# A change to a kernel

A Trainium2 kernel in raw Bass. Each change is traced through the code before it is run; then its result is given, and at the end why.

## The inputs

From the reference program:

~~~python
kernel_name = 'mk_conv_preact_d2_conv_nchw256_r2_5adcac'
_drawn_inputs = setup_inputs
def setup_inputs(seed: int=0):
    np.random.seed(seed)
    _w = jnp.asarray
    def _rec_inputs():
        import jax
        import jax.numpy as jnp
        _gk = jax.random.key(seed)
        x = -0.0003929 + 0.9999 * jax.random.normal(jax.random.fold_in(_gk, 1), (16, 128, 32, 32), jnp.float32)
        return x
    x = _rec_inputs()
    def _L0_conv_setup():
        import jax, jax.numpy as jnp
        import numpy as np
        from jax import lax
        BN_EPS = 1e-05
        key = jax.random.key(seed)
        ks = jax.random.split(key, 4)
        B, C1, H, W = (16, 128, 32, 32)
        E, C2, K = (4, 128, 3)
        x = jax.random.normal(ks[0], (B, C1, H, W), dtype=jnp.float32)
        w_route = jax.random.normal(ks[1], (E, C1), dtype=jnp.float32) * 0.02
        b_route = jnp.zeros((E,), dtype=jnp.float32)
        w_experts = jax.random.normal(ks[2], (E, C2, C1, K, K), dtype=jnp.float32) * 0.02
        bn_gamma = jnp.ones((C2,), dtype=jnp.float32)
        bn_beta = jnp.zeros((C2,), dtype=jnp.float32)
        bn_mean = jnp.zeros((C2,), dtype=jnp.float32)
        bn_var = jnp.ones((C2,), dtype=jnp.float32)
        return {'x': x, 'w_route': w_route, 'b_route': b_route, 'w_experts': w_experts, 'bn_gamma': bn_gamma, 'bn_beta': bn_beta, 'bn_mean': bn_mean, 'bn_var': bn_var}
    _L0_conv_all = _L0_conv_setup()
    _L0_conv_in = {k: v for k, v in _L0_conv_all.items() if k in ('w_route', 'b_route', 'w_experts', 'bn_gamma', 'bn_beta', 'bn_mean', 'bn_var')}
    del _L0_conv_all
    def _L1_conv_setup():
        import jax, jax.numpy as jnp
        import numpy as np
        key = jax.random.key(seed)
        kx, kw = jax.random.split(key)
        x = jax.random.normal(kx, (32, 128, 56, 56), dtype=jnp.float32)
        W = jax.random.normal(kw, (128, 128, 3, 3), dtype=jnp.float32)
        return {'x': x, 'W': W}
    _L1_conv_all = _L1_conv_setup()
    _L1_conv_in = {k: v for k, v in _L1_conv_all.items() if k in ('W',)}
    del _L1_conv_all
    return {'x': x, 'L0_conv_w_route': _L0_conv_in['w_route'], 'L0_conv_b_route': _L0_conv_in['b_route'], 'L0_conv_w_experts': _L0_conv_in['w_experts'], 'L0_conv_bn_gamma': _L0_conv_in['bn_gamma'], 'L0_conv_bn_beta': _L0_conv_in['bn_beta'], 'L0_conv_bn_mean': _L0_conv_in['bn_mean'], 'L0_conv_bn_var': _L0_conv_in['bn_var'], 'L1_conv_W': _L1_conv_in['W']}
def setup_inputs(seed=0):
    import zlib
    import numpy as np
    out = dict(_drawn_inputs(seed))
    spreads = {'L0_conv_b_route': (0.0, 0.381),
     'L0_conv_bn_gamma': (1.0, 0.2),
     'L0_conv_bn_beta': (0.0, 0.1),
     'L0_conv_bn_mean': (0.0, 0.1),
     'L0_conv_bn_var': (1.0, 0.2)}
    factors = {'L0_conv_w_route': 52.774}
    for name, (base, spread) in spreads.items():
        noise = np.random.default_rng([zlib.crc32(name.encode()), seed]).standard_normal(out[name].shape)
        drawn = base * np.exp(spread * noise) if base else spread * noise
        out[name] = jnp.asarray(drawn.astype(out[name].dtype))
    for name, factor in factors.items():
        out[name] = (out[name] * factor).astype(out[name].dtype)
    return out
~~~

## The kernel

This version passes the check below. Parts that the changes do not touch are left out, as marked.

~~~python
from contextlib import ExitStack
import numpy as np
import concourse.bass as bass
from concourse import mybir
F32 = mybir.dt.float32
F16 = mybir.dt.float16
I32 = mybir.dt.int32
ALU = mybir.AluOpType
ACT = mybir.ActivationFunctionType
B, C, H, W = 16, 128, 32, 32
E, K = 4, 3
HW = H * W
GSIZE = 4
PH = H + 2
KCO = K * C
BANK = 512
GN_EPS = 1e-5
BN_EPS = 1e-5
ACT_SCALE = 256.0
ROOT_HW = 32.0
TILES, TROWS = H // 4, 4
# ... lines 22 to 27 left out
DIRECT_PARTS = ((G1, (1,)), (G1, (0, 2)), (G0, (0, 1, 2)), (G2, (0, 1, 2)))
TAP_ORDER = (4, 3, 5, 1, 0, 2, 7, 6, 8)
MID, IN = 0, 1
LAG = 3
CHAINS = B + LAG
# ... lines 33 to 39 stand in the diff
    out_v = out.rearrange("b c h w -> b c (h w)")
    we_v = w_experts.rearrange("p k e x o -> p k e (x o)")
    x_quarters = x.rearrange("b c (s h) w -> b s c (h w)", s=QUARTERS)
    ws_v = w_sign.rearrange("p y x o -> p (y x o)")
    with ExitStack() as ctx:
        def sb(name, shape, dt=F32):
            return ctx.enter_context(nc.sbuf_tensor(name, shape, dt))
        def psum(name, shape):
            return ctx.enter_context(nc.psum_tensor(name, shape, F32))
        def sem(name):
            return ctx.enter_context(nc.semaphore(name))
        X = sb("X", [C, B * HW])
        we = sb("we", [C, E, K, KCO])
        U = [sb(f"U{p}", [C, K, KCO]) for p in range(RING)]
        UM = [sb(f"UM{p}", [C, 4, KCO]) for p in range(2)]
        even = sb("even", [C, 2, KCO])
        xn = [sb(f"xn{p}", [C, PH, W]) for p in range(RING)]
        e_rows = sb("e_rows", [C, TILES, TROWS, W])
# ... lines 58 to 80 left out
        bn_full = sb("bn_full", [C, 1])
        bn_mscale = sb("bn_mscale", [C, 1])
        bn_shift = sb("bn_shift", [C, 1])
        bn_direct = sb("bn_direct", [C, 1])
# ... lines 85 to 92 stand in the diff
        var = sb("var", [C, CHAINS, 2])
        dev = sb("dev", [C, B])
        dev2 = sb("dev2", [C, CHAINS, 2])
        spread = sb("spread", [C, CHAINS, 2])
        ve = sb("ve", [C, CHAINS, 2])
        rstd = sb("rstd", [C, CHAINS, 2])
        nbias = sb("nbias", [C, CHAINS, 2])
        ysum = sb("ysum", [C, B])
        zr = sb("zr", [C, B])
        pooled = sb("pooled", [C, B, E])
        th = sb("th", [C, B, E])
        route = sb("route", [C, B, E])
        pb = psum("pb", [C, TILES, 2, W])
        pa = psum("pa", [C, TILES, 2, W])
# ... lines 107 to 109 left out
        ps = psum("ps", [C, BANK])
# ... lines 111 to 115 left out
        zeroed = sem("zeroed")
# ... lines 117 to 122 left out
        route_prm_ready = sem("route_prm_ready")
        ws_ready = sem("ws_ready")
        parts_ready = sem("parts_ready")
        agg_ready = sem("agg_ready")
        nm_in_ready = sem("nm_in_ready")
        nm_mid_ready = sem("nm_mid_ready")
        var_in_ready = sem("var_in_ready")
        var_mid_ready = sem("var_mid_ready")
        gnm_ready = sem("gnm_ready")
        dev_ready = sem("dev_ready")
        dev2_ready = sem("dev2_ready")
        spread_ready = sem("spread_ready")
        gvar_ready = sem("gvar_ready")
        ve_ready = sem("ve_ready")
        rstd_ready = sem("rstd_ready")
        nbias_mid_ready = sem("nbias_mid_ready")
        nbias_in_ready = sem("nbias_in_ready")
        zr_ready = sem("zr_ready")
        pooled_ready = sem("pooled_ready")
# ... lines 142 to 148 stand in the diff
        kernel_ready = sem("kernel_ready")
        e_ready = sem("e_ready")
        f_ready = sem("f_ready")
        v_ready = sem("v_ready")
        direct_ready = sem("direct_ready")
        m_ready = sem("m_ready")
        minus_ready = sem("minus_ready")
        sums_ready = sem("sums_ready")
        outer_ready = sem("outer_ready")
# ... lines 158 to 163 stand in the diff
        lo_ready = sem("lo_ready")
        conv_ready = sem("conv_ready")
        evacuated = sem("evacuated")
        h_stored = [sem(f"h_stored{i}") for i in range(B - LATE)]
        out_added = [sem("out_added0"), sem("out_added1")]
# ... lines 169 to 175 stand in the diff
            n = HW // QUARTERS
            return img(0)[:, q * n:(q + 1) * n]
        def flat(ap):
            return ap.rearrange("p a b -> p (a b)")
        def flat3(ap):
            return ap.rearrange("p t k w -> p (t k w)")
        def wait(eng, s, n):
            if n > 0:
                eng.wait_ge(s, n)
# ... lines 185 to 190 left out
        def kernel_part(u, part):
            g, taps = DIRECT_PARTS[part]
            row = u[:, g, :].rearrange("p (k n) -> p k n", k=K)
            return row[:, taps[0]:taps[-1] + 1:max(taps[-1] - taps[0], 2) if len(taps) == 2 else 1, :]
        def direct_bank(i):
            return (pc, pd)[i + 2 - ND]
        def cols(c):
            return (IN if c < LAG else MID), (2 if c < B else 1)
        def small_bank(c):
            return pc[:, c - 1, :] if c in (1, 2) else ps[:]
        def gnm(c, a, b):
            return small_bank(c)[:, 2 * c + a:2 * c + b]
        def gvar(c, a, b):
            return small_bank(c)[:, 64 + 2 * c + a:64 + 2 * c + b]
        def logits(c):
            return small_bank(c)[:, 128 + E * c:128 + E * (c + 1)]
        def dma_added_before(i):
            return sum(1 for j in range(i % 2, i, 2) if j not in DVE_RESIDUAL)
        def h_before(i):
            return sum(1 for j in DVE_RESIDUAL if j < i)
        def wait_h(eng, i):
            if i == B - 1:
                eng.wait_ge(h_ready, h_before(i) + 2)
            elif i in DVE_RESIDUAL:
                eng.wait_ge(h_ready, h_before(i) + 1)
            else:
# ... lines 217 to 222 stand in the diff
            if i == B - 1:
                return ((BANK, BANK + BANK // 2), (0, BANK), (BANK + BANK // 2, HW))
            return ((0, BANK), (BANK, HW))
        def conv_psum(first, last):
            bank = first // BANK
            if last - first < BANK and last == HW:
# ... lines 229 to 234 left out
        def _(sp):
            def load(i):
                sp.dma_start(img(i), x_v[i, :, :]).then_inc(x_loaded[i], 16)
            def load_row(slot, row):
                sp.dma_start(we[:, :, slot, :], we_v[:, row, :, :]).then_inc(we_loaded[slot], 16)
# ... lines 240 to 265 left out
        def _(pool):
# ... lines 267 to 271 left out
            def residual(i):
                pool.wait_ge(silu_ready, silus(i))
                g.dma_start(img(i), flat3(y[i % 2][:]), accum_op=ALU.add).then_inc(added[i % 2], 16)
# ... lines 275 to 300 left out
        def _(pe):
            mm_ = nc.tensor.matmul
            def warm(products):
                for n in range(products):
                    mm_(pd[:, 0, 0:C], ones[:], ones[:], start=True, stop=True)
            def group_means(c):
                a, b = cols(c)
                if b > IN:
                    pe.wait_ge(nm_in_ready, c + 1)
                if a == MID:
                    pe.wait_ge(nm_mid_ready, c - LAG + 1)
                if c > 2:
                    wait(pe, nbias_mid_ready, c - LAG)
                    pe.wait_ge(nbias_in_ready, min(c, B))
                    pe.wait_ge(dev_ready, min(c, B))
                    pe.wait_ge(th_ready, min(c, B))
                mm_(gnm(c, a, b), gsum[:], nm[:, c, a:b], start=True, stop=True).then_inc(gnm_ready, 1)
            def group_vars(c):
                a, b = cols(c)
                pe.wait_ge(spread_ready, columns_to(c))
                mm_(gvar(c, a, b), gmat[:], spread[:, c, a:b], start=True, stop=True).then_inc(gvar_ready, 1)
            def route_logits(i):
                pe.wait_ge(pooled_ready, i + 1)
                mm_(logits(i), ones[:], pooled[:, i, :], start=True, stop=True).then_inc(logits_ready, 1)
            def direct_part(i, part, half):
# ... lines 326 to 332 stand in the diff
                for kx in taps:
                    c0, c1 = reach(kx, 0, W, W)
                    mm = mm_(rows[:, r0 - half * (H // 2):r1 - half * (H // 2), c0:c1],
                             U[i % RING][:, slot, kx * C:(kx + 1) * C],
                             xn[i % RING][:, r0 + ky:r1 + ky, c0 + kx - 1:c1 + kx - 1],
                             start=(part == 0), stop=(last and kx == taps[-1]))
# ... lines 339 to 346 left out
            def minus_points(t):
                r = rank(t)
                pe.wait_ge(v_ready, 5 * r + 2)
                wait(pe, minus_ready, r)
# ... lines 351 to 362 left out
            def end_points(t):
                r = rank(t)
                pe.wait_ge(v_ready, 5 * r + 5)
                wait(pe, y_ready, 4 * r)
# ... lines 367 to 369 left out
            def product(i, part, tap, first, last):
                ky, kx = tap // K, tap % K
                r0, r1 = reach(ky, first // W, last // W, H)
                c0, c1 = reach(kx, 0, W, W)
                rows = conv_psum(first, last).rearrange("p (h w) -> p h w", w=W)
                mm = mm_(rows[:, r0 - first // W:r1 - first // W, c0:c1], ws[:, tap * C:(tap + 1) * C],
                         (hi, lo)[part][i % 2][:, r0 + ky - 1:r1 + ky - 1, c0 + kx - 1:c1 + kx - 1],
# ... lines 377 to 398 stand in the diff
                    if part == 0 and (first, last) == three:
                        pe.wait_ge(sums_ready, 2 * (B - ND))
                    for tap in TAP_ORDER:
                        product(i, part, tap, first, last)
            pe.wait_ge(zeroed, 2)
# ... lines 404 to 416 stand in the diff
            direct_part(0, 2, 0)
            group_means(2)
            direct_part(0, 2, 1)
            group_vars(2)
# ... lines 421 to 423 left out
            for t in range(1, B + 1):
                c = t + LAG - 1
                if t < B:
# ... lines 427 to 432 left out
                    if t == 1:
                        group_vars(c)
                    end_points(t)
                if t == 1:
# ... lines 437 to 454 stand in the diff
            activation = nc.scalar.activation
            def mean_in(i):
                act.wait_ge(x_loaded[i], 16)
                wait(act, nm_in_ready, i)
                activation(junk["mean"][:], img(i), ACT.Identity, scale=-1.0 / (HW * ROOT_HW),
                           accum_out=nm[:, i, IN:IN + 1]).then_inc(nm_in_ready, 1)
            def var_in(i):
                act.wait_ge(nm_in_ready, i + 1)
                wait(act, var_in_ready, i)
                activation(junk["var"][:], img(i), ACT.Square, bias=nm[:, i, IN:IN + 1], scale=1.0 / ROOT_HW,
                           accum_out=var[:, i, IN:IN + 1]).then_inc(var_in_ready, 1)
            def mean_mid(i):
                c = i + LAG
                act.wait_ge(silu_ready, silus(i))
                activation(nm[:, c, MID:MID + 1], ysum[:, i:i + 1], ACT.Identity, bias=nm[:, i, IN:IN + 1],
                           scale=-1.0 / (HW * ROOT_HW)).then_inc(nm_mid_ready, 1)
            def var_mid(i):
                c = i + LAG
                wait_h(act, i)
                act.wait_ge(nm_mid_ready, i + 1)
# ... lines 475 to 499 stand in the diff
                activation(ve[:, c, a:b], gvar(c, a, b), ACT.Identity, bias=epsilon[:, 0:1],
                           scale=1.0 / ACT_SCALE ** 2).then_inc(ve_ready, 1)
            def bias(c, k):
                act.wait_ge(rstd_ready, c + 1)
                activation(nbias[:, c, k:k + 1], gnm(c, k, k + 1), ACT.Copy,
# ... lines 505 to 510 stand in the diff
                if i - RING >= ND:
                    act.wait_ge(v_ready, 5 * (rank(i - RING) + 1))
                elif i - RING >= 0:
                    act.wait_ge(direct_ready, 2 * (i - RING + 1))
                normalise_rows(i, 0, H)
            def normalise_rows(i, first, last):
                act.wait_ge(nbias_in_ready, i + 1)
                activation(xn[i % RING][:, 1 + first:1 + last, :],
                           img(i).rearrange("p (h w) -> p h w", h=H)[:, first:last, :], ACT.Identity,
                           bias=nbias[:, i, IN:IN + 1], scale=rstd[:, i, IN:IN + 1]).then_inc(xn_ready, 1)
            def routing(i):
                act.wait_ge(logits_ready, i + 1)
                activation(th[:, i, :], logits(i), ACT.Tanh, scale=0.5).then_inc(th_ready, 1)
                act.wait_ge(th_ready, i + 1)
                activation(route[:, i, :], th[:, i, :], ACT.Copy, bias=0.5, scale=0.5).then_inc(route_ready, 1)
            def mix(i):
                act.wait_ge(route_ready, i + 1)
                if i - RING >= ND:
                    act.wait_ge(m_ready, 3 * (rank(i - RING) + 1))
                elif i - RING >= 0:
                    act.wait_ge(direct_ready, 2 * (i - RING + 1))
                for g in range(K):
                    act.wait_ge(we_loaded[g], 16)
                activation(flat(U[i % RING][:]), flat(we[:, 0, :, :]), ACT.Copy,
                           scale=route[:, i, 0:1]).then_inc(mix_first, 1)
            def mix_first_part(i, part):
                act.wait_ge(route_ready, i + 1)
                act.wait_ge(we_loaded[DIRECT_PARTS[part][0]], 16)
                activation(kernel_part(U[i % RING], part), kernel_part(we[:, 0, :, :], part), ACT.Copy,
                           scale=route[:, i, 0:1]).then_inc(mix_first, 1)
            def sign_weights():
                act.wait_ge(ws_loaded, 16)
                activation(ws[:], ws_raw[:], ACT.Sign).then_inc(ws_ready, 1)
            def copy_minus(t):
                r = rank(t)
                act.wait_ge(m_ready, 3 * r + 1)
                wait(act, sums_ready, 2 * r)
                activation(minus[:], flat3(pb[:]), ACT.Copy).then_inc(minus_ready, 1)
            def silu(i):
                if i == 0:
                    act.wait_ge(bn_ready, 5)
                if i < ND:
                    act.wait_ge(direct_ready, 2 * (i + 1))
                    activation(flat3(y[i % 2][:]), flat(direct_bank(i)[:]), ACT.Silu, bias=bn_shift[:, 0:1],
                               scale=bn_direct[:, 0:1], accum_out=ysum[:, i:i + 1]).then_inc(silu_ready, 1)
                elif i < B - 1:
                    act.wait_ge(y_ready, 4 * (rank(i) + 1))
                    activation(flat3(y[i % 2][:]), flat3(y[i % 2][:]), ACT.Silu, bias=bn_shift[:, 0:1],
                               scale=bn_tiles[:, 0:1], accum_out=ysum[:, i:i + 1]).then_inc(silu_ready, 1)
                else:
# ... lines 561 to 574 stand in the diff
            def split_hn(i):
                c = i + LAG
                wait(act, lo_ready, i)
                activation(hn[:], img(i), ACT.Identity, bias=nbias[:, c, MID:MID + 1],
                           scale=rstd[:, c, MID:MID + 1]).then_inc(hn_ready, 1)
            def evacuate(i):
# ... lines 581 to 583 left out
                activation(ev[i % 2][:], flat(pc[:]), ACT.Copy, scale=1.0 / ACT_SCALE).then_inc(evacuated, 1)
            for q in (1, 3):
                act.dma_start(quarter(q), x_quarters[0, q, :, :]).then_inc(x_quarter_loaded[q], 16)
            act.wait_ge(zeroed, 1)
            activation(warm_out[:], nhalf[:, 0:1], ACT.Silu)
            act.wait_ge(zeroed, 3 + RING)
# ... lines 590 to 608 stand in the diff
            var_in(2)
# ... lines 610 to 615 stand in the diff
            routing(2)
# ... lines 617 to 632 stand in the diff
                    evacuate(t - 2)
                bias(c, MID)
                split_hi(t - 1)
                if c < B:
                    bias(c, IN)
# ... lines 638 to 645 left out
                    mean_in(c + 1)
                if c < B:
                    routing(c)
# ... lines 649 to 655 stand in the diff
            split_hn(B - 1)
        @block.vector
        def _(dve):
            v = nc.vector
            def group_matrix():
# ... lines 661 to 664 left out
                v.scalar_tensor_tensor(out=gsum[:], in0=gdist[:], scalar=0.0, in1=gge[:], op0=ALU.is_le,
                                       op1=ALU.mult).then_inc(gmat_ready, 1)
                dve.wait_ge(gmat_ready, 1)
                v.tensor_scalar(gmat[:], gsum[:], 1.0 / ROOT_HW, None, ALU.mult).then_inc(gmat_ready, 1)
            def parameters():
                dve.wait_ge(prm_loaded, 16)
                v.tensor_scalar(bn_ve[:], prm[:, P_VAR:P_VAR + 1], BN_EPS, None, ALU.add).then_inc(bn_ve_ready, 1)
                v.tensor_scalar(bshare[:], prm[:, P_BROUTE:P_BROUTE + E], 1.0 / C, None, ALU.mult) \
# ... lines 673 to 713 stand in the diff
                if e == 1:
                    dve.wait_ge(mix_first, firsts_before(i) + 1)
                else:
                    dve.wait_ge(mixed, mixes_before(i) + e - 1)
                v.scalar_tensor_tensor(out=flat(U[i % RING][:]), in0=flat(we[:, e, :, :]), scalar=route[:, i, e:e + 1],
                                       in1=flat(U[i % RING][:]), op0=ALU.mult, op1=ALU.add).then_inc(mixed, 1)
            def even_rows(i):
# ... lines 721 to 723 left out
                dve.wait_ge(mixed, mixes_before(i + 1))
                v.tensor_tensor(even[:, 0, :], u[:, G0, :], u[:, G2, :], ALU.add).then_inc(even_ready, 1)
                v.scalar_tensor_tensor(out=even[:, 1, :], in0=u[:, G2, :], scalar=4.0, in1=u[:, G0, :],
                                       op0=ALU.mult, op1=ALU.add).then_inc(even_ready, 1)
            def kernel_rows(i, sign):
                if i < ND or i >= B:
                    return
                u, um, r = U[i % RING], UM[i % 2], rank(i)
                first = M1 if sign < 0 else P1
                dve.wait_ge(even_ready, 2 * r + 1)
                v.tensor_tensor(um[:, first, :], even[:, 0, :], u[:, G1, :], ALU.subtract if sign < 0 else ALU.add) \
                 .then_inc(kernel_ready, 1)
# ... lines 736 to 749 stand in the diff
                if i < ND or i >= B:
                    return
                r, vi = rank(i), V[i % 2]
                dve.wait_ge(e_ready, r + 1)
                v.tensor_tensor(vi[:, :, M1, :], e_rows[:, :, 2, :], e_rows[:, :, 1, :], ALU.subtract) \
                 .then_inc(v_ready, 1)
                dve.wait_ge(f_ready, r + 1)
                v.scalar_tensor_tensor(out=vi[:, :, M2, :], in0=f_rows[:, :, 0, :], scalar=-2.0,
                                       in1=f_rows[:, :, 1, :], op0=ALU.mult, op1=ALU.add).then_inc(v_ready, 1)
                v.tensor_tensor(vi[:, :, P1, :], e_rows[:, :, 2, :], e_rows[:, :, 1, :], ALU.add) \
                 .then_inc(v_ready, 1)
                v.scalar_tensor_tensor(out=vi[:, :, P2, :], in0=f_rows[:, :, 0, :], scalar=2.0,
                                       in1=f_rows[:, :, 1, :], op0=ALU.mult, op1=ALU.add).then_inc(v_ready, 1)
# ... lines 763 to 771 left out
            def inverse_inner(t):
# ... lines 773 to 784 left out
                v.scalar_tensor_tensor(out=yt[:, :, 1, :], in0=diffs[:, :, 1, :], scalar=-0.5, in1=diffs[:, :, 0, :],
                                       op0=ALU.mult, op1=ALU.add).then_inc(y_ready, 1)
                v.tensor_tensor(yt[:, :, 2, :], sums[:, :, 0, :], sums[:, :, 1, :], ALU.subtract).then_inc(y_ready, 1)
            def inverse_outer(t):
# ... lines 789 to 791 left out
                for a, b in ((0, TILES // 2), (TILES // 2, TILES)) if t == B - 1 else ((0, TILES),):
                    for k, row, scale in ((0, 0, K_ZERO), (1, 3, K_INF)):
                        v.scalar_tensor_tensor(out=yt[:, a:b, row, :], in0=pe_[:, a:b, k, :], scalar=scale,
                                               in1=outer[:, a:b, k, :], op0=ALU.mult, op1=ALU.add) \
                         .then_inc(y_ready, 1)
            def residual(i):
                dve.wait_ge(silu_ready, silus(i))
                v.tensor_tensor(img(i), flat3(y[i % 2][:]), img(i), ALU.add).then_inc(h_ready, 1)
# ... lines 800 to 816 stand in the diff
            def output_part(i, n):
                first, last = out_parts(i)[n]
                dve.wait_ge(conv_ready, 2 * i + 1 + n)
                part = img(i)[:, first:last]
                v.scalar_tensor_tensor(out=part, in0=conv_psum(first, last), scalar=1.0 / ACT_SCALE, in1=part,
                                       op0=ALU.mult, op1=ALU.add).then_inc(out_ready, 1)
            group_matrix()
# ... lines 824 to 866 stand in the diff
                mix(t + 1, 3)
                even_rows(t + 1)
                kernel_rows(t + 1, -1)
# ... lines 870 to 895 left out
~~~

## The check

Each version is built for the chip and then run in the instruction-level simulator with its race detector on. The run must end, and the outputs must be finite and agree with the reference within bounds. A version can fail by a data race, a semaphore race, a deadlock, NaN or inf, wrong values, a read of memory that it has not written, or a refusal by the build. The simulator fills memory that was never written with NaN and refuses most reads of bytes that still belong to an earlier tile.

## Change 1, to the kernel above

~~~diff
--- before.py
+++ after.py
@@ -33,7 +33,7 @@
 LATE = 2
 RING = 3
 QUARTERS = 4
-WARM = (7, 3)
+WARM = (9, 2, 4, 8)
 P_GAMMA, P_BETA, P_MEAN, P_VAR, P_WROUTE, P_BROUTE, P_COLS = 0, 1, 2, 3, 4, 8, 12
 def build(nc, x, w_experts, w_sign, params, out):
     x_v = x.rearrange("b c h w -> b c (h w)")
@@ -85,8 +85,13 @@
         bn_tiles = sb("bn_tiles", [C, 1])
         bshare = sb("bshare", [C, E])
         wroute = sb("wroute", [C, E])
-        parts = {i: sb(f"parts{i}", [C, n, 6]) for i, n in ((0, QUARTERS), (1, 2), (B - 1, 2))}
-        agg = {i: sb(f"agg{i}", [C, 2]) for i in (0, 1, B - 1)}
+        parts = {i: sb(f"parts{i}", [C, n, 6]) for i, n in ((0, QUARTERS), (1, 2))}
+        agg = {i: sb(f"agg{i}", [C, 2]) for i in (0, 1)}
+        first_dev = sb("first_dev", [C, E])
+        last_nm = sb("last_nm", [C, 1])
+        last_ysum = sb("last_ysum", [C, 1])
+        last_var = sb("last_var", [C, 1])
+        last_spread = sb("last_spread", [C, 1])
         junk = {n: sb(f"junk_{n}", [C, HW]) for n in ("mean", "var", "mid")}
         warm_out = sb("warm_out", [C, 1])
         nm = sb("nm", [C, CHAINS, 2])
@@ -142,7 +147,9 @@
         logits_ready = sem("logits_ready")
         th_ready = sem("th_ready")
         route_ready = sem("route_ready")
+        first_dev_ready = sem("first_dev_ready")
         xn_ready = sem("xn_ready")
+        xn_low_ready = sem("xn_low_ready")
         mix_first = sem("mix_first")
         mixed = sem("mixed")
         even_ready = sem("even_ready")
@@ -158,6 +165,8 @@
         y_ready = sem("y_ready")
         silu_ready = sem("silu_ready")
         added = [sem("added0"), sem("added1")]
+        last_nm_ready = sem("last_nm_ready")
+        last_spread_ready = sem("last_spread_ready")
         h_ready = sem("h_ready")
         hi_ready = sem("hi_ready")
         hn_ready = sem("hn_ready")
@@ -169,7 +178,7 @@
         out_ready = sem("out_ready")
         stored = sem("stored")
         ND = 1
-        DVE_RESIDUAL = (0, B - 2, B - 1)
+        DVE_RESIDUAL = (0, B - 1)
         def img(i):
             return X[:, i * HW:(i + 1) * HW]
         def quarter(q):
@@ -217,6 +226,8 @@
                 eng.wait_ge(added[i % 2], 16 * (dma_added_before(i) + 1))
         def silus(i):
             return i + 1 + (i == B - 1)
+        def his(i):
+            return i + 2 + (i == B - 1)
         def columns_to(c):
             return sum(cols(k)[1] - cols(k)[0] for k in range(c + 1))
         def out_parts(i):
@@ -326,7 +337,9 @@
                 slot, taps = DIRECT_PARTS[part]
                 ky = {G0: 0, G1: 1, G2: 2}[slot]
                 last = part == len(DIRECT_PARTS) - 1
-                pe.wait_ge(xn_ready, 1 if i == part == half == 0 else i + 2)
+                pe.wait_ge(xn_ready, i + 1)
+                if i == 0 and half == 1:
+                    pe.wait_ge(xn_low_ready, 1)
                 pe.wait_ge(mixed, mixes_before(i) + (E - 1) * (part + 1))
                 r0, r1 = reach(ky, half * (H // 2), (half + 1) * (H // 2), H)
                 rows = direct_bank(i)[:, half, :].rearrange("p (h w) -> p h w", w=W)
@@ -377,22 +390,24 @@
                          start=(part == 0 and tap == TAP_ORDER[0]), stop=(part == 1 and tap == TAP_ORDER[-1]))
                 if part == 1 and tap == TAP_ORDER[-1]:
                     mm.then_inc(conv_ready, 1)
-            def sign_half(i, part, half):
-                if half == 0:
-                    pe.wait_ge((hi_ready, lo_ready)[part], i + 1)
-                    if part == 0:
+            def sign_half(i, part, half, taps=TAP_ORDER):
+                if part == 0:
+                    pe.wait_ge(hi_ready, 1 if i == half == 0 else his(i))
+                    if half == 0:
                         wait(pe, evacuated, min(i, B - LATE))
-                for tap in TAP_ORDER:
+                else:
+                    pe.wait_ge(lo_ready, i + 1)
+                for tap in taps:
                     product(i, part, tap, half * BANK, (half + 1) * BANK)
             def sign_conv_last():
                 i = B - 1
                 one, two, three = out_parts(i)
                 for part, (first, last) in ((0, two), (0, one), (1, one), (1, two), (0, three), (1, three)):
                     if part == 0 and (first, last) == two:
-                        pe.wait_ge(hi_ready, B)
+                        pe.wait_ge(hi_ready, his(i) - 1)
                         pe.wait_ge(out_ready, 1)
                     if part == 0 and (first, last) == one:
-                        pe.wait_ge(hi_ready, B + 1)
+                        pe.wait_ge(hi_ready, his(i))
                         pe.wait_ge(out_ready, 2)
                     if part == 1 and (first, last) == one:
                         pe.wait_ge(lo_ready, B)
@@ -404,13 +419,15 @@
             warm(WARM[0])
             pe.wait_ge(gmat_ready, 2)
             group_means(0)
+            warm(WARM[1])
             group_vars(0)
+            warm(WARM[2])
+            group_means(1)
             route_logits(0)
-            group_means(1)
-            group_vars(1)
-            warm(WARM[1])
+            warm(WARM[3])
             direct_part(0, 0, 0)
             direct_part(0, 0, 1)
+            group_vars(1)
             direct_part(0, 1, 0)
             route_logits(1)
             direct_part(0, 1, 1)
@@ -437,18 +454,22 @@
                     pe.wait_ge(ws_ready, 1)
                 if t == B:
                     sign_conv_last()
+                elif t == B - 1:
+                    sign_half(t - 1, 0, 0)
+                    sign_half(t - 1, 0, 1, TAP_ORDER[:5])
+                    group_means(c + 1)
+                    sign_half(t - 1, 0, 1, TAP_ORDER[5:])
+                    sign_half(t - 1, 1, 0, TAP_ORDER[:5])
+                    group_vars(c + 1)
+                    sign_half(t - 1, 1, 0, TAP_ORDER[5:])
+                    sign_half(t - 1, 1, 1)
                 else:
                     sign_half(t - 1, 0, 0)
                     sign_half(t - 1, 0, 1)
                     if c < B:
                         route_logits(c)
-                    if t == B - 1:
-                        group_means(c + 1)
                     sign_half(t - 1, 1, 0)
-                    if t < B - 1:
-                        group_means(c + 1)
-                    else:
-                        group_vars(c + 1)
+                    group_means(c + 1)
                     sign_half(t - 1, 1, 1)
         @block.scalar
         def _(act):
@@ -475,25 +496,62 @@
                 wait(act, var_mid_ready, i)
                 activation(junk["mid"][:], img(i), ACT.Square, bias=nm[:, c, MID:MID + 1], scale=1.0 / ROOT_HW,
                            accum_out=var[:, c, MID:MID + 1]).then_inc(var_mid_ready, 1)
-            def deviations(c):
+            def last_mean():
+                i, c = B - 1, CHAINS - 1
+                act.wait_ge(silu_ready, silus(i) - 1)
+                activation(last_nm[:], ysum[:, i:i + 1], ACT.Identity, bias=nm[:, i, IN:IN + 1],
+                           scale=-1.0 / (HW * ROOT_HW)).then_inc(last_nm_ready, 1)
+                act.wait_ge(silu_ready, silus(i))
+                act.wait_ge(last_nm_ready, 1)
+                activation(nm[:, c, MID:MID + 1], last_ysum[:], ACT.Identity, bias=last_nm[:, 0:1],
+                           scale=-1.0 / (HW * ROOT_HW)).then_inc(nm_mid_ready, 1)
+            def last_variance():
+                i, c = B - 1, CHAINS - 1
+                act.wait_ge(nm_mid_ready, i + 1)
+                for half in range(2):
+                    act.wait_ge(h_ready, h_before(i) + half + 1)
+                    wait(act, var_mid_ready, i + half)
+                    activation(junk["mid"][:, 0:BANK], img(i)[:, half * BANK:(half + 1) * BANK], ACT.Square,
+                               bias=nm[:, c, MID:MID + 1], scale=1.0 / ROOT_HW,
+                               accum_out=(var[:, c, MID:MID + 1], last_var[:])[half]).then_inc(var_mid_ready, 1)
+                    if half == 0:
+                        squares(c)
+                        act.wait_ge(dev2_ready, columns_to(c))
+                        act.wait_ge(var_mid_ready, i + 1)
+                        activation(last_spread[:], dev2[:, c, MID:MID + 1], ACT.Identity, bias=var[:, c, MID:MID + 1],
+                                   scale=float(HW)).then_inc(last_spread_ready, 1)
+                act.wait_ge(last_spread_ready, 1)
+                act.wait_ge(var_mid_ready, i + 2)
+                activation(spread[:, c, MID:MID + 1], last_spread[:], ACT.Identity,
+                           bias=last_var[:, 0:1]).then_inc(spread_ready, 1)
+            def squares(c):
                 a, b = cols(c)
                 act.wait_ge(gnm_ready, c + 1)
                 if b > IN:
                     act.wait_ge(nm_in_ready, c + 1)
-                    act.wait_ge(var_in_ready, c + 1)
                 if a == MID:
                     act.wait_ge(nm_mid_ready, c - LAG + 1)
-                    act.wait_ge(var_mid_ready, c - LAG + 1)
                 for k in range(a, b):
                     activation(dev2[:, c, k:k + 1], gnm(c, k, k + 1), ACT.Square, bias=nm[:, c, k:k + 1],
                                scale=-1.0 / ROOT_HW).then_inc(dev2_ready, 1)
-                if b > IN:
+            def add_variance(c, k):
+                a, b = cols(c)
+                act.wait_ge(dev2_ready, columns_to(c) - (b - 1 - k))
+                if k == IN:
+                    act.wait_ge(var_in_ready, c + 1)
+                else:
+                    act.wait_ge(var_mid_ready, c - LAG + 1)
+                activation(spread[:, c, k:k + 1], dev2[:, c, k:k + 1], ACT.Identity, bias=var[:, c, k:k + 1],
+                           scale=float(HW)).then_inc(spread_ready, 1)
+            def deviation(c):
+                if c < B:
                     activation(dev[:, c:c + 1], gnm(c, IN, IN + 1), ACT.Identity, bias=nm[:, c, IN:IN + 1],
                                scale=-1.0 / ROOT_HW).then_inc(dev_ready, 1)
-                for k in range(a, b):
-                    act.wait_ge(dev2_ready, columns_to(c) - (b - 1 - k))
-                    activation(spread[:, c, k:k + 1], dev2[:, c, k:k + 1], ACT.Identity, bias=var[:, c, k:k + 1],
-                               scale=float(HW)).then_inc(spread_ready, 1)
+            def deviations(c):
+                squares(c)
+                for k in range(*cols(c)):
+                    add_variance(c, k)
+                deviation(c)
             def variance(c):
                 a, b = cols(c)
                 act.wait_ge(gvar_ready, c + 1)
@@ -505,6 +563,7 @@
                            scale=rstd[:, c, k:k + 1]).then_inc((nbias_mid_ready, nbias_in_ready)[k], 1)
             def pooled_plane(i):
                 act.wait_ge(dev_ready, i + 1)
+                act.wait_ge(rstd_ready, i + 1)
                 activation(zr[:, i:i + 1], dev[:, i:i + 1], ACT.Copy, scale=rstd[:, i, IN:IN + 1]) \
                     .then_inc(zr_ready, 1)
             def normalise(i):
@@ -561,14 +620,14 @@
                     for half in range(2):
                         act.wait_ge(y_ready, 4 * rank(i) + 4 + 2 * half)
                         part = flat3(y[i % 2][:, half * (TILES // 2):(half + 1) * (TILES // 2), :, :])
-                        activation(part, part, ACT.Silu, bias=bn_shift[:, 0:1], scale=bn_tiles[:, 0:1]) \
-                            .then_inc(silu_ready, 1)
+                        activation(part, part, ACT.Silu, bias=bn_shift[:, 0:1], scale=bn_tiles[:, 0:1],
+                                   accum_out=(ysum[:, i:i + 1], last_ysum[:])[half]).then_inc(silu_ready, 1)
             def split_hi(i):
                 c = i + LAG
                 act.wait_ge(nbias_mid_ready, i + 1)
                 if i >= 2:
                     act.wait_ge(conv_ready, 2 * (i - 1))
-                for first, last in ((0, H // 2 + 1), (H // 2 + 1, H)) if i == B - 1 else ((0, H),):
+                for first, last in ((0, H // 2 + 1), (H // 2 + 1, H)) if i in (0, B - 1) else ((0, H),):
                     activation(hi[i % 2][:, first:last, :], img(i).rearrange("p (h w) -> p h w", h=H)[:, first:last, :],
                                ACT.Identity, bias=nbias[:, c, MID:MID + 1], scale=rstd[:, c, MID:MID + 1]) \
                         .then_inc(hi_ready, 1)
@@ -590,19 +649,17 @@
             deviations(0)
             variance(0)
             bias(0, IN)
-            pooled_plane(0)
             normalise_rows(0, 0, H // 2 + 1)
             routing(0)
             mix_first_part(0, 0)
+            mix_first_part(0, 1)
             deviations(1)
-            mix_first_part(0, 1)
-            normalise_rows(0, H // 2 + 1, H)
+            mix_first_part(0, 2)
             variance(1)
-            mix_first_part(0, 2)
             bias(1, IN)
             pooled_plane(1)
+            mix_first_part(0, 3)
             normalise(1)
-            mix_first_part(0, 3)
             routing(1)
             mix(1)
             mean_in(2)
@@ -610,6 +667,7 @@
             deviations(2)
             mean_in(3)
             variance(2)
+            var_in(3)
             bias(2, IN)
             pooled_plane(2)
             normalise(2)
@@ -617,16 +675,18 @@
             mix(2)
             silu(0)
             mean_mid(0)
-            var_in(3)
+            squares(LAG)
+            add_variance(LAG, IN)
+            deviation(LAG)
+            sign_weights()
+            var_mid(0)
+            add_variance(LAG, MID)
+            copy_minus(1)
             for t in range(1, B):
                 c = t + LAG - 1
-                if t == 1:
-                    copy_minus(t)
-                var_mid(t - 1)
-                deviations(c)
-                if t == 1:
-                    sign_weights()
-                else:
+                if t > 1:
+                    var_mid(t - 1)
+                    deviations(c)
                     copy_minus(t)
                 variance(c)
                 if t >= 2:
@@ -649,7 +709,8 @@
                     mix(c)
                 if c + 1 < B:
                     var_in(c + 1)
-            deviations(CHAINS - 1)
+            last_mean()
+            last_variance()
             variance(CHAINS - 1)
             bias(CHAINS - 1, MID)
             split_hi(B - 1)
@@ -673,41 +734,59 @@
                  .then_inc(route_prm_ready, 1)
                 v.tensor_scalar(wroute[:], prm[:, P_WROUTE:P_WROUTE + E], -ROOT_HW / ACT_SCALE, None, ALU.mult) \
                  .then_inc(route_prm_ready, 1)
-            def batch_norm():
+            def bn_factor():
                 dve.wait_ge(bn_rs_ready, 1)
                 v.tensor_tensor(bn_full[:], bn_rs[:], prm[:, P_GAMMA:P_GAMMA + 1], ALU.mult).then_inc(bn_ready, 1)
+            def bn_scales():
                 dve.wait_ge(bn_ready, 1)
                 v.tensor_tensor(bn_mscale[:], bn_full[:], prm[:, P_MEAN:P_MEAN + 1], ALU.mult).then_inc(bn_ready, 1)
                 v.tensor_scalar(bn_direct[:], bn_full[:], 1.0 / ACT_SCALE, None, ALU.mult).then_inc(bn_ready, 1)
                 v.tensor_scalar(bn_tiles[:], bn_full[:], INVERSE_SCALE / ACT_SCALE, None, ALU.mult) \
                  .then_inc(bn_ready, 1)
+            def bn_offset():
                 dve.wait_ge(bn_ready, 2)
                 v.tensor_tensor(bn_shift[:], prm[:, P_BETA:P_BETA + 1], bn_mscale[:], ALU.subtract) \
                  .then_inc(bn_ready, 1)
             def part_stats(i, n):
                 size = HW // parts[i].shape[1]
                 v.bn_stats(parts[i][:, n, :], img(i)[:, n * size:(n + 1) * size]).then_inc(parts_ready, 1)
-            def aggregate(i, c, k, nm_ready, var_ready):
-                dve.wait_ge(parts_ready, {0: QUARTERS, 1: QUARTERS + 2, B - 1: QUARTERS + 4}[i])
+            def aggregate(i):
+                dve.wait_ge(parts_ready, QUARTERS + 2 * i)
                 v.bn_aggr(agg[i][:], parts[i][:]).then_inc(agg_ready, 1)
-                dve.wait_ge(agg_ready, 1 + (0, 1, B - 1).index(i))
-                v.tensor_scalar(nm[:, c, k:k + 1], agg[i][:, 0:1], -1.0 / ROOT_HW, None, ALU.mult) \
-                 .then_inc(nm_ready, 1)
-                v.tensor_scalar(var[:, c, k:k + 1], agg[i][:, 1:2], 1.0, None, ALU.mult).then_inc(var_ready, 1)
+                dve.wait_ge(agg_ready, i + 1)
+                v.tensor_scalar(nm[:, i, IN:IN + 1], agg[i][:, 0:1], -1.0 / ROOT_HW, None, ALU.mult) \
+                 .then_inc(nm_in_ready, 1)
+                v.tensor_scalar(var[:, i, IN:IN + 1], agg[i][:, 1:2], 1.0, None, ALU.mult).then_inc(var_in_ready, 1)
+            def first_routes():
+                dve.wait_ge(dev_ready, 1)
+                dve.wait_ge(route_prm_ready, 2)
+                v.tensor_scalar(first_dev[:], wroute[:], dev[:, 0:1], None, ALU.mult).then_inc(first_dev_ready, 1)
+            def first_pooled():
+                dve.wait_ge(first_dev_ready, 1)
+                dve.wait_ge(rstd_ready, 1)
+                v.scalar_tensor_tensor(out=pooled[:, 0, :], in0=first_dev[:], scalar=rstd[:, 0, IN:IN + 1],
+                                       in1=bshare[:], op0=ALU.mult, op1=ALU.add).then_inc(pooled_ready, 1)
+            def first_low_rows():
+                dve.wait_ge(nbias_in_ready, 1)
+                dve.wait_ge(zeroed, 3 + RING)
+                first = H // 2 + 1
+                v.tensor_scalar(xn[0][:, 1 + first:1 + H, :],
+                                img(0).rearrange("p (h w) -> p h w", h=H)[:, first:H, :], rstd[:, 0, IN:IN + 1],
+                                nbias[:, 0, IN:IN + 1], ALU.mult, ALU.add).then_inc(xn_low_ready, 1)
             def pool_routes(c):
                 if c < B:
-                    dve.wait_ge(zr_ready, c + 1)
+                    dve.wait_ge(zr_ready, c)
                     v.scalar_tensor_tensor(out=pooled[:, c, :], in0=wroute[:], scalar=zr[:, c:c + 1], in1=bshare[:],
                                            op0=ALU.mult, op1=ALU.add).then_inc(pooled_ready, 1)
-            def mix_part(i, part):
-                n = len(DIRECT_PARTS) * i + part
-                dve.wait_ge(mix_first, n + 1)
-                for e in range(1, E):
-                    if e > 1:
-                        dve.wait_ge(mixed, (E - 1) * n + e - 1)
-                    u = kernel_part(U[i % RING], part)
-                    v.scalar_tensor_tensor(out=u, in0=kernel_part(we[:, e, :, :], part), scalar=route[:, i, e:e + 1],
-                                           in1=u, op0=ALU.mult, op1=ALU.add).then_inc(mixed, 1)
+            def mix_part(part, e):
+                n = (E - 1) * part + e - 1
+                if e == 1:
+                    dve.wait_ge(mix_first, part + 1)
+                else:
+                    dve.wait_ge(mixed, n)
+                u = kernel_part(U[0], part)
+                v.scalar_tensor_tensor(out=u, in0=kernel_part(we[:, e, :, :], part), scalar=route[:, 0, e:e + 1],
+                                       in1=u, op0=ALU.mult, op1=ALU.add).then_inc(mixed, 1)
             def mix(i, e):
                 if i < ND or i >= B:
                     return
@@ -736,14 +815,17 @@
                 dve.wait_ge(even_ready, 2 * r + 2)
                 v.scalar_tensor_tensor(out=um[:, first + 1, :], in0=u[:, G1, :], scalar=2.0 * sign,
                                        in1=even[:, 1, :], op0=ALU.mult, op1=ALU.add).then_inc(kernel_ready, 1)
-            def transform_sums(i):
+            def all_rows(i):
+                if i < ND or i >= B:
+                    return
+                dve.wait_ge(xn_ready, i + 1)
+                v.scalar_tensor_tensor(out=flat3(e_rows[:]), in0=flat(xn[i % RING][:, 0:H, :]), scalar=-4.0,
+                                       in1=flat(xn[i % RING][:, 2:2 + H, :]), op0=ALU.mult, op1=ALU.add) \
+                 .then_inc(e_ready, 1)
+            def inner_rows(i):
                 if i < ND or i >= B:
                     return
                 rows = lambda first: xn[i % RING][:, first:first + H, :].rearrange("p (t k) w -> p t (k w)", k=TROWS)
-                dve.wait_ge(xn_ready, i + 2)
-                v.scalar_tensor_tensor(out=flat3(e_rows[:]), in0=flat(xn[i % RING][:, 0:H, :]), scalar=-4.0,
-                                       in1=flat(xn[i % RING][:, 2:2 + H, :]), op0=ALU.mult, op1=ALU.add) \
-                 .then_inc(e_ready, 1)
                 v.tensor_tensor(f_rows[:].rearrange("p t k w -> p t (k w)"), rows(2)[:, :, W:3 * W],
                                 rows(0)[:, :, W:3 * W], ALU.subtract).then_inc(f_ready, 1)
             def transform(i):
@@ -800,17 +882,13 @@
             def residual_last():
                 i = B - 1
                 for half in range(2):
-                    dve.wait_ge(silu_ready, i + 1 + half)
+                    dve.wait_ge(silu_ready, silus(i) - 1 + half)
                     part = img(i)[:, half * BANK:(half + 1) * BANK]
                     rows = flat3(y[i % 2][:, half * (TILES // 2):(half + 1) * (TILES // 2), :, :])
                     v.tensor_tensor(part, rows, part, ALU.add).then_inc(h_ready, 1)
-                for half in range(2):
-                    dve.wait_ge(h_ready, h_before(i) + half + 1)
-                    part_stats(i, half)
-                aggregate(i, CHAINS - 1, MID, nm_mid_ready, var_mid_ready)
             def low_part(i):
                 dve.wait_ge(hn_ready, i + 1)
-                dve.wait_ge(hi_ready, i + 1 + (i == B - 1))
+                dve.wait_ge(hi_ready, his(i))
                 if i >= 2:
                     dve.wait_ge(conv_ready, 2 * (i - 1))
                 v.tensor_tensor(flat(lo[i % 2][:]), hn[:], flat(hi[i % 2][:]), ALU.subtract).then_inc(lo_ready, 1)
@@ -824,43 +902,51 @@
             for q in range(QUARTERS):
                 dve.wait_ge(x_quarter_loaded[q], 16)
                 part_stats(0, q)
-            aggregate(0, 0, IN, nm_in_ready, var_in_ready)
+            aggregate(0)
             parameters()
-            dve.wait_ge(route_prm_ready, 2)
             dve.wait_ge(x_loaded[1], 16)
             part_stats(1, 0)
-            pool_routes(0)
+            first_routes()
             part_stats(1, 1)
-            aggregate(1, 1, IN, nm_in_ready, var_in_ready)
-            mix_part(0, 0)
+            aggregate(1)
+            first_pooled()
+            first_low_rows()
             mix_part(0, 1)
-            batch_norm()
             mix_part(0, 2)
+            mix_part(0, 3)
+            mix_part(1, 1)
+            mix_part(1, 2)
+            mix_part(1, 3)
+            mix_part(2, 1)
+            bn_factor()
+            mix_part(2, 2)
+            bn_scales()
+            mix_part(2, 3)
+            bn_offset()
             pool_routes(1)
-            mix_part(0, 3)
-            transform_sums(1)
+            mix_part(3, 1)
+            mix_part(3, 2)
+            mix_part(3, 3)
+            all_rows(1)
+            inner_rows(1)
             transform(1)
             mix(1, 1)
             mix(1, 2)
+            pool_routes(2)
             mix(1, 3)
-            pool_routes(2)
             even_rows(1)
             kernel_rows(1, -1)
             kernel_rows(1, 1)
             for t in range(1, B):
-                transform_sums(t + 1)
+                all_rows(t + 1)
                 if t == 1:
                     residual(0)
+                inner_rows(t + 1)
                 transform(t + 1)
-                if t > 1:
-                    mix(t + 1, 1)
-                if t - 1 in DVE_RESIDUAL and t - 1 >= ND:
-                    residual(t - 1)
+                mix(t + 1, 1)
                 inverse_sums(t)
                 inverse_inner(t)
                 inverse_outer(t)
-                if t == 1:
-                    mix(t + 1, 1)
                 low_part(t - 1)
                 mix(t + 1, 2)
                 pool_routes(t + LAG - 1)
~~~

### Trace

1. The diff in order:
 - `WARM` becomes four counts, all into `pd`.
 - `parts` and `agg` lose image 15. New tiles are `first_dev`, `last_nm`, `last_ysum`, `last_var` and `last_spread`, with four new semaphores.
 - `DVE_RESIDUAL` becomes (0, 15), and `his(i)` counts `hi_ready`.
 - PE: `xn_low_ready` wait, `sign_half` with a tap list, new order of the opening chains, and chain 18 placed inside image 14's sign convolution.
 - ACT: `deviations` is split into `squares`, `add_variance` and `deviation`; `last_mean` and `last_variance` are new; `split_hi(0)` runs in two parts.
 - DVE: `first_routes`, `first_pooled`, `first_low_rows`, `mix_part(part, e)`, and `all_rows`/`inner_rows`; image 15's statistics leave `residual_last`.

2. Residual counts. `h_ready` gets 1 from image 0 and 2 from image 15. `h_before(15)` = 1, so `wait_h(15)` asks for 3, which matches. Image 14 goes to the DMA: `dma_added_before(14)` = 6 (images 2 to 12), so the wait is 112. The Pool loop that issues it is left out. `output_part(14)` writes `img(14)` after `conv_ready`, which descends from `hi_ready`, the norm bias and `var_mid(14)`, and that last one waits through `wait_h`. The DMA is therefore ordered before the write.

3. `hi_ready`. Image 0 adds 2, images 1 to 14 add 1 each, image 15 adds 2, for a total of 18. `his(0)` = 2, `his(1)` = 3, `his(15)` = 18. The first half of image 0 waits for 1 and reads hi rows 0 to 16; the first part of `split_hi` writes exactly 17 rows. `low_part` uses `his(i)`. These counts agree.

4. First image rows. ACT writes `xn[0]` rows 1 to 17, and `first_low_rows` writes rows 18 to 32 after `zeroed` 3+RING and `nbias_in_ready` 1. Half 0 reads up to row 17; half 1 waits for `xn_low_ready`. `xn_ready` now counts one per image, and both `direct_part` and `all_rows` ask for `i + 1`. Operands are SBUF tiles and [C, 1] scalars, legal on VectorE.

5. Opening order, checked for a cycle. PE runs means(0), vars(0), means(1), logits(0), parts (0,0,0) and (0,0,1), then vars(1). `group_means(1)` needs `nm_in_ready` 2; DVE reaches `aggregate(1)` after `first_routes`, which needs `dev_ready` 1 from ACT's `deviations(0)`, itself needing only means(0). ACT gives `mix_first` 1 and 2 before `deviations(1)` and 3 before `variance(1)`. Part 3 follows `variance(1)`, whose `group_vars(1)` needs only part 0 mixed (`mixed` 3). `pool_routes(c)` waits for `zr_ready` c, because `pooled_plane(0)` is gone. No cycle appears.

6. Chain 18 at t = 15. `group_means(18)` needs `nm_mid_ready` 16 from `last_mean`, and `group_vars(18)` needs `spread_ready` 32. The column sum is 3 + 26 + 3 = 32. Both now stand before `conv_ready` 29. Could DVE wait for 29 before `residual_last`? The old order needed `aggregate` inside `residual_last` for `group_means(18)`, before part 1 could raise 29, so the left-out DVE order must already place `residual_last` earlier. Chain 18 writes `ps`, while sign convolution 14 accumulates in another tensor, so the open accumulation there is untouched.

7. Last variance. `last_var`, `last_spread` and `last_ysum` each have a writer before their read, with a wait on its increment. The two half sums plus `HW * dev2` form the same quantity as the other chains. The values agree.

8. Who holds bank `ps` in chain 0? `small_bank(0)` is `ps[:]`, one 2 KiB bank: `gnm` at columns 0 and 1, `gvar` at 64 and 65, `logits` at 128 onward. The old `deviations` issued `dev2`, then `dev`, then `spread`; all three are ACT instructions, and the Trainium skill's PSUM page calls ScalarE's queue strict FIFO. `spread_ready` therefore came behind the `dev` read of `gnm`.
 The new `deviations` runs `squares(c)`, then `add_variance(c, k)`, which raises `spread_ready`, and only then `deviation(c)`, `activation(dev[:, c:c + 1], gnm(c, IN, IN + 1), ...)`.

9. Question: does anything keep `group_vars(0)` off the bank during that read? Its only wait is `pe.wait_ge(spread_ready, columns_to(c))`, here 1. That is met when the spread activation completes. The next ACT instruction, `deviation(0)`, reads `ps` column 1 while PE writes `ps` column 65. No `dev_ready` wait stands on PE between means(0) and vars(0). The `dev_ready` wait in `group_means` applies only for c > 2 and is later. `warm(WARM[1])` stands in front of the `spread_ready` wait and adds no order. The columns differ, but all 128 partitions and the bank are shared. The PSUM page says TensorE write against ScalarE read on one bank and quadrant collides even at disjoint columns, and that the guard must be by bank. Nothing closes this.

10. The same shape recurs. For t > 1, `deviations(c)` again raises both spread counts before `deviation(c)`, against `group_vars(c)` in `ps`. Chain 3 escapes because `deviation(LAG)` precedes `add_variance(LAG, MID)`. Chain 1 meets it in `pc[:, 0, :]`, although `direct_part` work stands between.

11. A second one lies in `route_logits(0)`. Formerly `pooled_ready` came through `pooled_plane(0)`, issued on ACT after `bias(0, IN)`. Now `first_pooled` needs only `first_dev_ready` and `rstd_ready` 1. `bias(0, IN)` also starts at `rstd_ready` 1 and reads `gnm(0)` in `ps`, while PE may write `logits(0)` into the same bank. `first_low_rows` waits for `nbias_in_ready`, but after `first_pooled` has raised `pooled_ready`. This pair is unordered too.

12. Weighing. Counts, shapes and queue orders hold, with some Pool and DVE lines unseen. The unordered pair of step 9 exists on every schedule and comes in the first chain, with the read and the write released by the same increment. Step 11 follows shortly after. The forecast is a data race by PSUM bank conflict between PE's `group_vars(0)` and ACT's `deviation(0)`. The remaining doubt is whether disjoint columns in one bank are reported.

Verdict before the run: it fails with a data race (chance of passing: 22 in 100).

### Result

The version failed with a data race.

~~~text
PsumBankConflict: PSUM bank conflict (core 0): PE WRITE(ps) and the earlier Activation READ(ps) both use PSUM bank 7, partitions 0-31, and nothing orders them: the earlier instruction is Activation instruction #6 and engine PE is only synchronized with Activation instructions through #5.
Prior Instruction I-1603 : ACT Activation out=[dt.float32@dev_set:[[16, 128], [1, 1]]] in=[dt.float32@ps_set+1:[[512, 128], [1, 1]], dt.float32@nm_set+1:[[38, 128], [1, 1]], -0.03125, 0] func=ActivationFunctionType.Identity  update:S[dev_ready]++1
Current Instruction I-265 :  PE Matmult wait:S[spread_ready]>=1 out=[dt.float32@ps_set+65:[[512, 128], [1, 1]]] in=[dt.float32@spread_set+1:[[38, 128], [1, 1]], dt.float32@gmat_set:[[128, 128], [1, 128]]] start_tensor_calc=True stop_tensor_calc=True tile_size=(128, 128) tile_position=(0, 0)  update:S[gvar_ready]++1
~~~

## Trying a fix

Step 9 found it: Activation #6 is `deviation(0)`, reading `ps` column 1, and the PE write at `ps+65` is `group_vars(0)`, released by `spread_ready` 1 from #5. The `dev` read must precede the spread increments in ACT order. Step 11's pair, `bias(0, IN)` against `logits(0)`, also lacks order; `route_logits` needs `nbias_in_ready`.

~~~diff
--- before.py
+++ after.py
@@ -333,4 +333,5 @@
             def route_logits(i):
                 pe.wait_ge(pooled_ready, i + 1)
+                pe.wait_ge(nbias_in_ready, i + 1)
                 mm_(logits(i), ones[:], pooled[:, i, :], start=True, stop=True).then_inc(logits_ready, 1)
             def direct_part(i, part, half):
@@ -550,7 +551,7 @@
             def deviations(c):
                 squares(c)
+                deviation(c)
                 for k in range(*cols(c)):
                     add_variance(c, k)
-                deviation(c)
             def variance(c):
                 a, b = cols(c)
~~~

Every spread increment now follows the `dev` read on ACT, so `group_vars` is ordered after it in chains 0, 1, 2 and later; chain 3 already was. The logits write waits for the bias read. `bias(0, IN)` needs only `rstd_ready` 1, so the new wait closes no cycle for image 0, and no count changes. The remaining risk is a fault hidden behind the first, most likely in the reordered tail or the left-out Pool and DVE lines. Chance of passing: 80 in 100.

The patched version passed the check.

The pass confirms that issuing the `dev` read first removes the reported conflict; the patched version was not run on a chip. The patch cures it and gives up two overlaps: the `dev` read with the spread path in every chain below `B` that `deviations` serves, and `bias(0, IN)` with `logits(0)`. No run tested the second hunk alone. The forecast's "Every spread increment now follows the `dev` read" is false: chain 3's first increment precedes it, but `group_vars(3)` waits for 5, past both of that chain's. The try's "must precede the spread increments in ACT order" is too strict: a wait for `dev_ready` in `group_vars` would also order the pair (not run).

## Why change 1 failed

The rule is on the Trainium skill's PSUM page: two engines that share a bank and quadrant must be ordered, even at disjoint columns. That page measured TensorE writes against ScalarE reads as `PSUM_COLLISION`, with mostly wrong data for the reader, so an overlap could raise that error and give wrong values on a chip (not run).

Before the change, ACT's in-order queue put the `dev` read ahead of every spread increment of its chain.

The trace in hindsight. The forecast was right. Steps 8 and 9 decided it; the result settles the doubt about disjoint columns.

Step 12, "the read and the write released by the same increment", is false: `deviation(0)` has no wait; only the matmul waits on `spread_ready`. Step 5, "itself needing only means(0)", is false: `add_variance(0, IN)` also waits for `var_in_ready` 1. Step 5, "needs only part 0 mixed", is false: `group_vars(1)` waits for `spread_ready` 2, and the PE work ahead of it needs `xn_low_ready` 1.

Step 6 infers the unprinted DVE order and sign-convolution bank; step 10's later `group_vars` calls are unprinted too. Step 10, "For t > 1, `deviations(c)` again raises both spread counts before `deviation(c)`", is false for t = 14 and 15: chains 16 and 17 have one column, so one count is raised, and `deviation(c)` issues nothing there because of `if c < B`. Step 11's pair was reported by no run; in the patched version the `nbias_in_ready` wait in `route_logits` orders it.

To carry over. When a change reorders activations on ScalarE, check that each PE write and every ScalarE access to the same PSUM bank and quadrant, at any column, are still ordered one way or the other. Either the PE write waits, directly or through other engines' waits, for an increment on the ScalarE access itself or on a later ScalarE compute instruction or drain, or that access comes after a wait for the PE write.
